# A change to a kernel

A Trainium2 kernel in Tile for eight cores. Each change is traced through the code before it is run; then its result is given, and at the end why.

## The inputs

From the reference program:

~~~python
kernel_name = 'mk_conv_seq_d1_conv_nchw256_86b073'
~~~

The reference program's inputs, by name, type and shape, before any split over the cores:

~~~text
x: bfloat16 [32, 256, 56, 56]
L0_conv_w1: bfloat16 [128, 128, 3, 3]
L0_conv_w2: bfloat16 [128, 128, 3, 3]
L0_conv_bn1_gamma: bfloat16 [128]
L0_conv_bn1_beta: bfloat16 [128]
L0_conv_bn1_mean: bfloat16 [128]
L0_conv_bn1_var: bfloat16 [128]
L0_conv_bn2_gamma: bfloat16 [128]
L0_conv_bn2_beta: bfloat16 [128]
L0_conv_bn2_mean: bfloat16 [128]
L0_conv_bn2_var: bfloat16 [128]
L0_conv_move0_bias: bfloat16 [128]
L0_conv_move1_bias: bfloat16 [128]
~~~

## The kernel

This version passes the check below.

~~~python
from concourse import mybir, bass
from concourse.libnrt import PhysicalAddress, logical_to_physical_core_id
from concourse.kernels.custom_comms.operand import get_peer_info
from concourse.masks import make_identity
BF = mybir.dt.bfloat16
F32 = mybir.dt.float32
OP = mybir.AluOpType
ACTF = mybir.ActivationFunctionType
EPS = 1e-5
NI = 4
HW = 56 * 56
CH = HW // 2
NCHUNK = 7 + 3 * NI
SLOTS = 4
ROWS = 7
G = 56 // ROWS
N = ROWS * 56
def input_shard_spec():
    return {}
def addr(arm, lg):
    return PhysicalAddress.from_phys(
        logical_to_physical_core_id(lg, arm.node_id_4), node_id=arm.node_id_4
    )
def kernel(tc, ins, outs):
    nc = tc.nc
    out = outs[0]
    x = ins["x"]
    ov = out.rearrange("(s k) (j f) h w -> k f j s (h w)", k=NI, f=4)
    pid = nc.sync.partition_id()
    root = pid == 0
    with (
        tc.sbuf_pool(name="const", bufs=1) as cst,
        tc.sbuf_pool(name="data", bufs=1) as dat,
        tc.sbuf_pool(name="work", bufs=3) as wk,
        tc.sbuf_pool(name="landp", bufs=SLOTS) as lp,
        tc.psum_pool(name="ps", bufs=5) as pp,
        tc.psum_pool(name="pss", bufs=1) as pss,
    ):
        A = [dat.tile([128, HW], BF, name=f"a{k}") for k in range(NI)]
        X2 = [[dat.tile([128, CH], BF, name=f"x2{k}{h}") for h in range(2)] for k in range(NI)]
        PT = [(0, 0, CH // 2), (0, CH // 2, CH)] + [(k, 0, CH) for k in range(1, NI)]
        PU = [dat.tile([128, c1_ - c0], BF, name=f"pu{t}") for t, (_, c0, c1_) in enumerate(PT)]
        BA = [dat.tile([128, 58, 58], BF, name=f"ba{k}") for k in range(2)]
        BX = [dat.tile([128, 58, 58], BF, name=f"bx{k}") for k in range(2)]
        FA = dat.tile([128, HW], BF, name="fa")
        FX = dat.tile([128, CH], BF, name="fx")
        ident = cst.tile([128, 128], BF, name="ident")
        prm = cst.tile([8, 128], BF, name="prm")
        prb = cst.tile([2, 128], BF, name="prb")
        pub = cst.tile([128, 2], BF, name="pub")
        w1r = cst.tile([128, 1152], BF, name="w1r")
        w2r = cst.tile([128, 1152], BF, name="w2r")
        xf = x.rearrange("b c h w -> b c (h w)")
        worker, feeder = pid != 0, pid == 1
        apid = nc.scalar.partition_id()
        aroot, aworker = apid == 0, apid != 0
        def own(k, lo, hi, p=pid):
            return xf[bass.ds(p * NI + k, 1), lo:hi, :].rearrange("o c f -> (o c) f")
        def half(h):
            return slice(CH * h, CH * h + CH)
        def load_pu(t, q=nc.sync, p=pid, **kw):
            k, c0, c1_ = PT[t]
            src = own(k, 192, 256, p).rearrange("c (h f) -> (c h) f", h=2)
            q.dma_start(out=PU[t][:], in_=src[:, c0:c1_], **kw)
        def load_x2(k, q=nc.sync, p=pid, **kw):
            for h in range(2):
                q.dma_start(out=X2[k][h][64:128, :], in_=own(k, 128, 192, p)[:, half(h)], **kw)
        def vec(n):
            return ins["L0_conv_" + n].rearrange("(o c) -> o c", o=1)
        bu0 = ins["L0_conv_move0_bias"].rearrange("(c h o) -> c h o", h=1, o=1)[64:128]
        bo1 = ins["L0_conv_move1_bias"].rearrange("(c h t) -> c h t", h=1, t=2)[:, :, 1:2]
        w2v = ins["L0_conv_w2"].rearrange("(j t) i h w -> t j (i h w)", t=2)
        def bias_p(p):
            nc.vector.tensor_scalar(p, p, pubf[:, 0:1], pubf[:, 1:2], OP.add, OP.add)
        def bias_x2(k, h):
            p = X2[k][h][64:128, :]
            nc.vector.tensor_scalar(p, p, b0x, None, OP.add)
        def border(t):
            nc.vector.memset(t[:, 0:1, :], 0.0)
            nc.vector.memset(t[:, 57:58, :], 0.0)
            nc.vector.memset(t[:, 1:57, 0:1], 0.0)
            nc.vector.memset(t[:, 1:57, 57:58], 0.0)
        pubf = cst.tile([128, 2], F32, name="pubf")
        def signs1():
            wb = cst.tile([128, 9, 128], BF, name="wb")
            i = w1r[:].rearrange("p (c k) -> p k c", k=9)
            nc.vector.tensor_scalar(wb[:], i, 0.0, 0.5, OP.is_ge, OP.subtract)
            return wb
        def signs2(wb, k):
            o = wb[:].rearrange("p k (t j) -> p k t j", t=2)
            i = w2r[:].rearrange("p (j t k) -> p k t j", t=2, k=9)
            nc.vector.tensor_scalar(o[:, k], i[:, k], 0.0, 0.5, OP.is_ge, OP.subtract)
        def turn(wb):
            pt = pss.tile([128, 2, 8, 128], BF, name="pt")
            ptf = pt[:].rearrange("p a b c -> p (a b) c")
            for k in range(9):
                nc.tensor.transpose(ptf[:, k], wb[:, k], ident[:])
            return ptf
        def copy_out(ptf, nm):
            wT = cst.tile([128, 9, 128], BF, name=f"wT{nm}")
            nc.vector.tensor_copy(wT[:, 0:5], ptf[:, 0:5])
            nc.scalar.copy(wT[:, 5:9], ptf[:, 5:9])
            return wT
        def binarize(dst, src, r0, r1):
            nc.vector.tensor_scalar(
                dst[:, 1 + r0 : 1 + r1, 1:57],
                src.rearrange("p (h w) -> p h w", w=56),
                0.0, 0.5, OP.is_ge, OP.subtract,
            )
        def binarize_a(k, h):
            binarize(BA[k % 2], A[k][:, half(h)], 28 * h, 28 * h + 28)
        b0x = b1e = s1 = c1 = s2 = c2 = hi1 = lo1 = w1T = w2T = None
        def conv(wT, src, g):
            ps = pp.tile([128, ROWS, 56], F32, name="ps")
            for k in range(9):
                dy, dx = divmod(k, 3)
                nc.tensor.matmul(
                    ps[:], lhsT=wT[:, k], rhs=src[:, ROWS * g + dy : ROWS * g + dy + ROWS, dx : dx + 56],
                    start=(k == 0), stop=(k == 8),
                )
            return ps
        gp = nc.gpsimd
        SYNC = mybir.DependencyInfo(mybir.DependencyClass.Sync, mybir.DependencyReason.DATA)
        def route(src, dst):
            i = get_peer_info(src, dst)
            return i.peer_pid, i.peer_routing_id, i.peer_dma_mask
        def arms():
            for arm in gp.switch_core_id(n=256):
                r = arm.logical % 8
                yield arm, r, [addr(arm, arm.logical - r + q) for q in range(8)]
        def signal(sem, local, arm, to, release):
            p, rid, mask = route(arm.pa, to)
            gp.remote_sem_update(sem, local, p, rid, mask & -mask, release=release)
        def transfer(dst, src, sem, local, arm, to):
            p, rid, mask = route(arm.pa, to)
            gp.remote_dma(dst, src, sem, local, p, rid, mask)
            return mask.bit_count()
        def top_up(sem, n):
            if n:
                gp.sem_inc(sem, n)
        slots = []
        told, outs_, now, issued, seen = (
            tc.alloc_semaphore(n) for n in ("told", "out", "now", "issued", "seen")
        )
        ends = {told: 0, outs_: 0}
        def credit():
            i = len(slots)
            land = lp.tile([128, 7, CH], BF, name="land")
            cr = tc.alloc_semaphore(f"credit{i}")
            slots.append((land, cr))
            ends[told] += 7
            with tc.tile_critical(name=f"credit{i}", done={(now, 1): [land[:]]}):
                gp.clobber_nop([gp.lower_ap(land[:])])
                gp.sem_inc(now, 1)
                for arm, r, peers in arms():
                    if r == 0:
                        for q in range(1, 8):
                            signal(cr, told, arm, peers[q], [land[:]])
                    else:
                        top_up(told, 7)
        stores = []
        def store(land, parts):
            done = []
            for dst, src in parts:
                d = nc.sync.dma_start(out=dst, in_=src, cond=root)
                if len(stores) >= 2:
                    for e in stores[-2]:
                        tc.add_manual_dep(d.ins, e.ins.name, SYNC)
                done.append(d)
            stores.append(done)
        sent = [0]
        def send(tile, pieces, parts):
            i = sent[0]
            sent[0] += 1
            while SLOTS <= len(slots) < min(i + 2, NCHUNK):
                credit()
            land, cr = slots[i]
            got = tc.alloc_semaphore(f"got{i}")
            out_ = outs_
            n = len(pieces)
            ends[out_] += 16 * n
            with tc.tile_critical(
                name=f"send{i}", done={(issued, 1): [land[:], tile[:]]}
            ):
                gp.clobber_nop([gp.lower_ap(land[:])])
                gp.keepalive_nop([gp.lower_ap(src) for _, _, src in pieces])
                for arm, r, peers in arms():
                    if r:
                        if cr is not None:
                            gp.wait_ge(cr, 1)
                        m = 0
                        for p0, p1, src in pieces:
                            w = src.shape[-1]
                            m += transfer(land[p0:p1, r - 1, 0:w], src, got, out_, arm, peers[0])
                        top_up(out_, 16 * n - m)
                        top_up(got, 80 * n)
                    else:
                        top_up(out_, 16 * n)
                gp.sem_inc(issued, 1)
            with tc.tile_critical(name=f"arrived{i}", done={(seen, 1): [land[:]]}):
                nc.sync.clobber_nop([nc.sync.lower_ap(land[:])])
                nc.sync.wait_ge(got, 80 * n)
                nc.sync.sem_inc(seen, 1)
            store(land, parts(land))
        fsem = {}
        def staged(k):
            if k == "p":
                return [FA[:, half(0)], FA[:, half(1)], FX[:]]
            if k == 2:
                return [A[3][:], X2[3][0][64:128, :], X2[3][1][64:128, :]]
            return [FA[:], FX[0:64, :], FX[64:128, :]]
        def stage_tiles(k):
            return [A[3][:], X2[3][0][:], X2[3][1][:]] if k == 2 else [FA[:], FX[:]]
        def fed_parts(k):
            if k == "p":
                return [p[:] for p in PU[2:]]
            return [A[k][:], X2[k][0][64:128, :], X2[k][1][64:128, :]]
        def fed_tiles(k):
            if k == "p":
                return [p[:] for p in PU[2:]]
            return [A[k][:], X2[k][0][:], X2[k][1][:]]
        def feed(k):
            got, out_, done = (tc.alloc_semaphore(f"f{n}{k}") for n in ("got", "out", "issued"))
            fsem[k] = got, out_
            dst, src = fed_parts(k), staged(k)
            with tc.tile_critical(name=f"feed{k}", done={(done, 1): fed_tiles(k) + stage_tiles(k)}):
                gp.clobber_nop([gp.lower_ap(d) for d in dst])
                gp.keepalive_nop([gp.lower_ap(d) for d in src])
                for arm, r, peers in arms():
                    if r == 1:
                        assert 48 == sum(transfer(d, f, got, out_, arm, peers[0]) for d, f in zip(dst, src))
                    else:
                        top_up(out_, 48)
                    if r:
                        top_up(got, 48)
                gp.sem_inc(done, 1)
        def fed(k):
            met = tc.alloc_semaphore(f"fed{k}")
            with tc.tile_critical(name=f"fed{k}", done={(met, 1): fed_tiles(k)}):
                gp.clobber_nop([gp.lower_ap(d) for d in fed_parts(k)])
                gp.wait_ge(fsem[k][0], 48)
                gp.sem_inc(met, 1)
        def free(k):
            left = tc.alloc_semaphore(f"free{k}")
            with tc.tile_critical(name=f"free{k}", done={(left, 1): stage_tiles(k)}):
                nc.sync.clobber_nop([nc.sync.lower_ap(t) for t in staged(k)])
                nc.sync.wait_ge(fsem[k][1], 48)
                nc.sync.sem_inc(left, 1)
        def stage(k):
            a, lo, hi = staged(k)
            nc.sync.dma_start(out=a, in_=xf[k, 0:128, :], cond=feeder)
            for h, d in enumerate((lo, hi)):
                nc.sync.dma_start(out=d, in_=xf[k, 128:192, half(h)], cond=feeder)
        def load(k):
            nc.sync.dma_start(out=A[k][:], in_=own(k, 0, 128), cond=worker)
            load_x2(k, cond=worker)
        def st(dst, src):
            nc.sync.dma_start(out=dst, in_=src, cond=root)
        def stage_p():
            for k, d in enumerate(staged("p")):
                src = xf[k + 1, 192:256, :].rearrange("c (h f) -> (c h) f", h=2)
                nc.sync.dma_start(out=d, in_=src, cond=feeder)
        def send_p(t, lo, hi):
            k, c0, _ = PT[t]
            ok = ov[k, 3].rearrange("c s (h f) -> c h s f", h=2)
            def parts(land):
                return [(ok[:, h, 1:, c0 + lo : c0 + hi], land[h::2, :, 0 : hi - lo]) for h in range(2)]
            send(PU[t], [(0, 128, PU[t][:, lo:hi])], parts)
        def own_p(t):
            k, c0, c1_ = PT[t]
            ok = ov[k, 3].rearrange("c s (h f) -> c h s f", h=2)
            for h in range(2):
                st(ok[:, h, 0, c0:c1_], PU[t][h::2, :])
        def send_q(k):
            def parts(land):
                return [(ov[k, 1][:, 1:, half(h)], land[64 * h : 64 * h + 64]) for h in range(2)]
            a = A[k]
            send(a, [(64 * h, 64 * h + 64, a[64:128, half(h)]) for h in range(2)], parts)
            st(ov[k, 1][:, 0, :], a[64:128, :])
        def send_r(k, h):
            x2 = X2[k][h]
            def parts(land):
                return [(ov[k, 2 * q][:, 1:, half(h)], land[64 * q : 64 * q + 64]) for q in range(2)]
            send(x2, [(0, 128, x2[:])], parts)
            for q in range(2):
                st(ov[k, 2 * q][:, 0, half(h)], x2[64 * q : 64 * q + 64, :])
        def evict(ps, s, c):
            t = wk.tile([128, N], F32, name="t")
            nc.scalar.activation(
                t[:], ps[:].rearrange("p h w -> p (h w)"), ACTF.Identity, bias=c[:], scale=s[:]
            )
            return t
        def conv1(k, hook=None, ready=()):
            a, bx = A[k], BX[k % 2]
            ready = list(ready)
            for g in range(G):
                cs = slice(N * g, N * g + N)
                x2 = X2[k][g // (G // 2)][:, N * (g % (G // 2)) : N * (g % (G // 2)) + N]
                t = evict(ready.pop(0) if ready else conv(w1T, BA[k % 2], g), s1, c1)
                nc.vector.tensor_tensor(a[:, cs], t[:], a[:, cs], OP.add)
                nc.vector.tensor_scalar(x2[0:64], a[0:64, cs], 1.0, -1.0, OP.min, OP.max)
                nc.vector.tensor_scalar(
                    a[64:128, cs], a[64:128, cs], hi1[64:128], lo1[64:128], OP.min, OP.max
                )
                binarize(bx, x2, ROWS * g, ROWS * g + ROWS)
                if hook:
                    hook(g)
        def conv2(k, hook=None):
            bx = BX[k % 2]
            for g in range(G):
                x2 = X2[k][g // (G // 2)][:, N * (g % (G // 2)) : N * (g % (G // 2)) + N]
                t = evict(conv(w2T, bx, g), s2, c2)
                nc.vector.tensor_tensor(x2, t[:], x2, OP.add)
                nc.vector.tensor_scalar(x2, x2, 1.0, -1.0, OP.min, OP.max)
                if g == G // 2 - 1:
                    send_r(k, 0)
                if hook:
                    hook(g)
            send_r(k, 1)
        with tc.manual_schedule():
            for _ in range(SLOTS):
                slots.append((lp.tile([128, 7, CH], BF, name="land"), None))
            lands = [land[:] for land, _ in slots]
            for q, v in enumerate((bu0, bo1)):
                v = v.broadcast_to((64, 2, 1))
                nc.gpsimd.dma_start(out=pub[:, q : q + 1], in_=v)
            make_identity(nc, ident[:])
            hello = tc.alloc_semaphore("hello")
            ends[hello] = 7
            ends[told] += 1
            with tc.tile_critical(name="open", done={(now, 1): lands}):
                gp.clobber_nop([gp.lower_ap(t) for t in lands])
                gp.sem_inc(now, 1)
                for arm, r, peers in arms():
                    if r:
                        signal(hello, told, arm, peers[0], lands)
                        top_up(hello, 7)
                    else:
                        top_up(told, 1)
            nc.scalar.dma_start(
                out=w1r[:], in_=ins["L0_conv_w1"].rearrange("o i h w -> o (i h w)")
            )
            load_pu(0)
            load_pu(1)
            for h in range(2):
                nc.sync.dma_start(out=A[0][:, half(h)], in_=own(0, 0, 128)[:, half(h)])
            def load_w2(**kw):
                for t in range(2):
                    nc.scalar.dma_start(out=w2r[64 * t : 64 * t + 64, :], in_=w2v[t], **kw)
            load_x2(0, nc.scalar, apid, cond=aroot)
            load_w2(cond=aroot)
            for i, n in enumerate(["move0_bias", "move1_bias"]):
                nc.scalar.dma_start(out=prb[i : i + 1, :], in_=vec(n))
            def load_bn(m, base):
                for i, n in enumerate(["gamma", "beta", "mean", "var"]):
                    nc.gpsimd.dma_start(out=prm[base + i : base + i + 1, :], in_=vec(f"bn{m}_{n}"))
            load_bn(1, 0)
            for t in PU[2:]:
                nc.vector.memset(t[:], 0.0)
            nc.vector.memset(FA[:], 0.0)
            nc.vector.memset(FX[:], 0.0)
            border(BA[0])
            nc.vector.tensor_copy(pubf[:], pub[:])
            bias_p(PU[0][:])
            bias_p(PU[1][:])
            wb1 = signs1()
            binarize_a(0, 0)
            w1T = copy_out(turn(wb1), "1")
            binarize_a(0, 1)
            load_pu(2, nc.scalar, apid, cond=aworker)
            load_x2(0, nc.scalar, apid, cond=aworker)
            load_pu(3, nc.scalar, apid, cond=aworker)
            load_w2(cond=aworker)
            load_pu(4, nc.scalar, apid, cond=aworker)
            own_p(0)
            own_p(1)
            send_p(0, 0, 392)
            send_p(0, 392, 784)
            load_bn(2, 4)
            send_p(1, 0, 784)
            bias_p(PU[2][:])
            stage(1)
            load(1)
            send_p(2, 0, 784)
            first = [conv(w1T, BA[0], g) for g in range(2)]
            pq = pss.tile([128, 6, 16], F32, name="pq")
            pr2 = prm[:].rearrange("r (j t) -> r t j", t=2)
            prb2 = prb[:].rearrange("r (j t) -> r t j", t=2)
            def columns(q, c0, rows, lo, hi):
                nc.tensor.matmul(
                    pq[0:64, q, c0 : c0 + rows], lhsT=lo, rhs=ident[0:rows, 0:rows], start=True, stop=True
                )
                nc.tensor.matmul(
                    pq[64:128, q, c0 : c0 + rows], lhsT=hi, rhs=ident[0:rows, 0:rows], start=True, stop=True
                )
            bl, bu, be, bo = prb[:, 0:64], prb[:, 64:128], prb2[:, 0], prb2[:, 1]
            for q, h in enumerate((bu, bo, bl, be)):
                columns(q, 0, 2, h, h)
            bv = cst.tile([128, 4, 2], F32, name="bv")
            nc.vector.tensor_copy(bv[:], pq[:, 0:4, 0:2])
            b0x, b1e = bv[64:128, 2, 0:1], bv[64:128, 3, 1:2]
            pq2 = pss.tile([128, 6, 16], F32, name="pq")
            pq = pq2
            columns(4, 0, 8, prm[:, 0:64], prm[:, 64:128])
            columns(5, 0, 8, pr2[:, 0], pr2[:, 1])
            pv = cst.tile([128, 2, 8], F32, name="pv")
            nc.vector.tensor_copy(pv[:], pq[:, 4:6, 0:8])
            sd = cst.tile([128, 2], F32, name="sd")
            for q in range(2):
                nc.vector.tensor_scalar(sd[:, q : q + 1], pv[:, q, 4 * q + 3 : 4 * q + 4], EPS, None, OP.add)
            nc.scalar.activation(sd[:], sd[:], ACTF.Sqrt)
            nc.vector.reciprocal(sd[:], sd[:])
            def bn_vectors(q, nm):
                inv = cst.tile([128, 1], F32, name=f"inv{nm}")
                s = cst.tile([128, 1], F32, name=f"s{nm}")
                c = cst.tile([128, 1], F32, name=f"c{nm}")
                gamma, beta, mean = (pv[:, q, 4 * q + i : 4 * q + i + 1] for i in range(3))
                nc.vector.tensor_tensor(inv[:], gamma, sd[:, q : q + 1], OP.mult)
                nc.vector.tensor_scalar(s[:], inv[:], 4.0, None, OP.mult)
                nc.vector.tensor_tensor(c[:], mean, inv[:], OP.mult)
                nc.vector.tensor_tensor(c[:], beta, c[:], OP.subtract)
                return s, c
            s1, c1 = bn_vectors(0, "1")
            s2, c2 = bn_vectors(1, "2")
            hi1 = cst.tile([128, 1], F32, name="hi1")
            lo1 = cst.tile([128, 1], F32, name="lo1")
            nc.vector.memset(hi1[0:64], 1.0)
            nc.vector.memset(lo1[0:64], -1.0)
            nc.vector.tensor_scalar(hi1[64:128], b1e, 1.0, None, OP.add)
            nc.vector.tensor_scalar(lo1[64:128], b1e, -1.0, None, OP.add)
            nc.vector.tensor_tensor(c1[64:128], c1[64:128], b1e, OP.add)
            border(BX[0])
            for h in range(2):
                bias_x2(0, h)
            feed(1)
            send_p(2, 784, CH)
            load(2)
            bias_p(PU[3][:])
            send_p(3, 0, CH)
            stage(2)
            wb2 = cst.tile([128, 9, 128], BF, name="wb2")
            turned = []
            def first_hook(g):
                if g == 5:
                    turned.append(copy_out(turn(wb2), "2"))
                if g == 1:
                    bias_p(PU[4][:])
                    send_p(4, 0, CH)
                    fed(1)
                    free(1)
                    stage(3)
                if g == 3:
                    border(BA[1])
                    border(BX[1])
                if g < 3:
                    for k in range(3 * g, 3 * g + 3):
                        signs2(wb2, k)
            def prepare(k):
                def hook(g):
                    if g in (2, 4):
                        binarize_a(k, g // 2 - 1)
                    if g in (5, 6):
                        bias_x2(k, g - 5)
                return hook
            conv1(0, first_hook, first)
            w2T = turned[0]
            send_q(0)
            feed(2)
            def second_hook(g):
                prepare(1)(g)
                if g == 6:
                    fed(2)
            conv2(0, second_hook)
            free(2)
            load(3)
            conv1(1, prepare(2))
            send_q(1)
            feed(3)
            conv1(2)
            send_q(2)
            fed(3)
            free(3)
            stage_p()
            bias_p(FA[:])
            bias_p(FX[:])
            conv2(1, prepare(3))
            conv1(3)
            send_q(3)
            feed("p")
            conv2(2)
            fed("p")
            for t in range(2, 5):
                own_p(t)
            conv2(3)
            fin = tc.alloc_semaphore("fin")
            with tc.tile_critical(name="fin", done={(fin, 1): [FA[:], FX[:]]}):
                gp.keepalive_nop([gp.lower_ap(FA[:]), gp.lower_ap(FX[:])])
                for sem, n in [*ends.items()] + [(fsem[k][1], 48) for k in fsem]:
                    gp.wait_ge(sem, n)
                gp.sem_inc(fin, 1)
~~~

## The check

Each version is built for the chip and then run in the instruction-level simulator with its race detector on. The run must end, and the outputs must be finite and agree with the reference within bounds. A version can fail by a data race, a semaphore race, a deadlock, NaN or inf, wrong values, a read of memory that it has not written, or a refusal by the build. The simulator fills memory that was never written with NaN and refuses most reads of bytes that still belong to an earlier tile. Tile gives a tile its slot at its first write; tiles of one tag take their slots in the order in which the code first writes them, while other ready work may be reordered; a deadlock over slots is found when the kernel is built.

## Change 1, to the kernel above

~~~diff
--- before.py
+++ after.py
@@ -355,18 +355,17 @@
                 for i, n in enumerate(["gamma", "beta", "mean", "var"]):
                     nc.gpsimd.dma_start(out=prm[base + i : base + i + 1, :], in_=vec(f"bn{m}_{n}"))
             load_bn(1, 0)
-            for t in PU[2:]:
-                nc.vector.memset(t[:], 0.0)
-            nc.vector.memset(FA[:], 0.0)
-            nc.vector.memset(FX[:], 0.0)
             border(BA[0])
             nc.vector.tensor_copy(pubf[:], pub[:])
             bias_p(PU[0][:])
             bias_p(PU[1][:])
+            nc.vector.memset(PU[2][:], 0.0)
             wb1 = signs1()
             binarize_a(0, 0)
+            nc.vector.memset(PU[3][:], 0.0)
             w1T = copy_out(turn(wb1), "1")
             binarize_a(0, 1)
+            nc.vector.memset(PU[4][:], 0.0)
             load_pu(2, nc.scalar, apid, cond=aworker)
             load_x2(0, nc.scalar, apid, cond=aworker)
             load_pu(3, nc.scalar, apid, cond=aworker)
@@ -376,8 +375,10 @@
             own_p(1)
             send_p(0, 0, 392)
             send_p(0, 392, 784)
+            send_p(1, 0, 784)
             load_bn(2, 4)
-            send_p(1, 0, 784)
+            nc.gpsimd.memset(FA[:], 0.0)
+            nc.gpsimd.memset(FX[:], 0.0)
             bias_p(PU[2][:])
             stage(1)
             load(1)
@@ -432,11 +433,11 @@
             border(BX[0])
             for h in range(2):
                 bias_x2(0, h)
-            feed(1)
             send_p(2, 784, CH)
             load(2)
             bias_p(PU[3][:])
             send_p(3, 0, CH)
+            feed(1)
             stage(2)
             wb2 = cst.tile([128, 9, 128], BF, name="wb2")
             turned = []
~~~

### Trace

1. The diff by hunk.
- Hunk 1: the memsets of `PU[2]`, `PU[3]`, `PU[4]` stay on VectorE but are spread among `bias_p`, `signs1`, `binarize_a` and `copy_out`. The memsets of `FA` and `FX` leave this place.
- Hunk 2: `send_p(1, 0, 784)` (chunk 2) goes ahead of `load_bn(2, 4)`. `FA` and `FX` are now zeroed by `nc.gpsimd.memset` after it, before `stage(1)`.
- Hunk 3: `feed(1)` moves from before `send_p(2, 784, CH)` (chunk 4) to after `send_p(3, 0, CH)` (chunk 5). No semaphore, tag or shape changes.

2. `PU[2:]`. Is every zero written before the conditional load and the first read? The three memsets precede `load_pu(2, nc.scalar, apid, cond=aworker)` in code, as do all three loads' sources of order. On the root the load is skipped and `bias_p(PU[2][:])` reads zeros; on workers the load overwrites them. Both writers and readers are tile accesses, so the waits are generated. `PU[4]` is zeroed after `binarize_a(0, 1)`, which needs `A[0]`, loaded unconditionally on sync. The scalar queue waits for VectorE there, and VectorE needs `w1T`'s half `nc.vector.tensor_copy`, which depends on PE only. No cycle.

3. `FA` and `FX` on GpSimd. Operand legality: SBUF, bf16, [128, 3136] and [128, 1568]; the Trainium skill lists memset among that engine's ordinary operations and bars it only from PSUM. First access of `FA` after the move: `stage(1)`, a sync DMA with `cond=feeder`, which follows in code. Nothing between the old place and the new one reads `FA` or `FX`.

4. Can `stage(1)` on sync and the memset on the Pool queue block each other? Pool order: open, `load_bn(1, 0)`, chunks 0, 1, 2, `load_bn(2, 4)`, the two memsets, then credit 4 and chunk 3. Chunks 0 to 2 have `cr` None, so `gp.wait_ge(cr, 1)` is not emitted. The loop `while SLOTS <= len(slots) < min(i + 2, NCHUNK)` at i=2 is 4 < 4, false, so no credit precedes the memsets. They need only `PU[0]`, `PU[1]` and fresh `land` tiles. Sync order: arrived 0, 1, 2 with stores, then `stage(1)`. Arrived 2 on the root needs seven peers' chunk 2, which waits for nothing from the root. Both queues advance.

5. Do cores that skip `stage(1)` get the zeros safely at `bias_p(FA[:])`? Sync waits for the Pool memset before the conditional DMA; `feed(1)` waits for that DMA; `free(1)`, `stage(3)` and `stage_p()` follow by tile dependencies on `FA` and `FX`. VectorE reads only after that chain. The Q7 warning about consecutive Pool instructions concerns Pool reads of another core's partitions; the feeder's `remote_dma` from `FA` has the waited-for `stage(1)` DMA in between.

6. `load_bn(2, 4)` after chunk 2. It writes `prm` rows 4 to 7, read by `columns(4, 0, 8, ...)` much later. The order is still write, then read, through a tracked tile.

7. `feed(1)` after chunk 5. Does chunk 4 or 5 need anything that `feed(1)` gives? Chunk 4 waits credit 4, raised on the root in the send of i=3 (4 < 5). Chunk 5 waits credit 5, raised in i=4 (5 < 6). In i=5 the root makes credit 6, which reuses the `land` slot of chunk 2 and waits for its stores. Those stores need arrived 2, from sends with no credit. None of these touches `A[1]`, `X2[1]` or `fsem[1]`.

8. Sync side of the same move. Root sync: arrived 4, stores, `load(2)`, arrived 5, stores, `stage(2)`. Arrived 5 needs the feeder's chunk 5, which now comes before its `feed(1)` and cannot wait behind it. `load(2)` writes `A[2]` and `X2[2]`, `stage(2)` writes `A[3]` and `X2[3]`; `feed(1)` writes `A[1]` and `X2[1]` from `FA`, `FX`. They are disjoint.

9. Could the feeder's remote write meet an earlier root access to `A[1]` or `X2[1]`? On the root `load(1)` is skipped, and the first compute on them is in `conv2(0, second_hook)`, after `fed(1)` waits for 48. The feeder now passes two credits from the root before feeding, so it is held back more than before.

10. Consumers: `fed(1)` and `free(1)` are in `first_hook` at g == 1, after the new place of `feed(1)`, so `fsem[1]` exists. Counts: got 48, out 48, on a pair of semaphores of their own; the feeder's `top_up(got, 48)` is local. `fin` waits on the same totals.

11. Weighing: no fault was met. The riskiest new access is the Pool memset of `FA` ahead of a sync DMA into it; `stage(1)` as the tracked next writer, with no credit wait ahead of the memset, closes it. The forecast is that the version passes.

Verdict before the run: it passes the check (chance of passing: 90 in 100).

### Result

The version passed the check.

## Why change 1 passed

A near version read memory that it had not written, or went out of bounds:

~~~text
concourse.bass_interp.WorkerFailure: Worker process crashed during simulation: 1 (exit code 1)
Worker 1 raised RuntimeError: Attempt to read data for sbuf tensor pu2_128 (id: 20) accessed memory that's uninitialized
~~~

From that version to this one:

~~~diff
--- before.py
+++ after.py
@@ -360,8 +360,11 @@
             bias_p(PU[0][:])
             bias_p(PU[1][:])
+            nc.vector.memset(PU[2][:], 0.0)
             wb1 = signs1()
             binarize_a(0, 0)
+            nc.vector.memset(PU[3][:], 0.0)
             w1T = copy_out(turn(wb1), "1")
             binarize_a(0, 1)
+            nc.vector.memset(PU[4][:], 0.0)
             load_pu(2, nc.scalar, apid, cond=aworker)
             load_x2(0, nc.scalar, apid, cond=aworker)
@@ -373,6 +376,8 @@
             send_p(0, 0, 392)
             send_p(0, 392, 784)
+            send_p(1, 0, 784)
             load_bn(2, 4)
-            send_p(1, 0, 784)
+            nc.gpsimd.memset(FA[:], 0.0)
+            nc.gpsimd.memset(FX[:], 0.0)
             bias_p(PU[2][:])
             stage(1)
~~~

The version holds because each of the five tiles whose zeroing the change moves, `PU[2]`, `PU[3]`, `PU[4]`, `FA` and `FX`, is still zeroed on every core before it is read.

The easiest place to break is `PU[2]`. `load_pu(2, nc.scalar, apid, cond=aworker)` skips the root, yet `bias_p(PU[2][:])` runs on all cores. The line that keeps this right is `nc.vector.memset(PU[2][:], 0.0)`, now placed before `wb1 = signs1()`; its siblings for `PU[3]` and `PU[4]` also precede their loads.

The near version lacks these three lines and stops with "Attempt to read data for sbuf tensor pu2_128" at uninitialized memory. The message names the tensor, not the reader or writer. The reader is likely `bias_p(PU[2][:])` on the core that skips the load; how "Worker 1" maps to a core is not printed. The rule that unwritten memory may as a rule not be read comes from the check and the message.

`FA` and `FX` have the same shape: `stage(1)` writes them only under `cond=feeder`, while `bias_p(FA[:])` and `bias_p(FX[:])` run everywhere. The near version lacks those memsets too, but it stops at `pu2_128`; a failure on `FA` or `FX` is not run. Here `nc.gpsimd.memset(FA[:], 0.0)` and its `FX` twin stand before `stage(1)`.

On a chip. No chip run of this version is shown, and a pass in the simulator leaves that open.

The trace in hindsight. Step 2 decided it: the root skips the load and reads zeros, which is the near version's fault closed. Steps 3 and 5 did the same for `FA` and `FX`.

The recount agrees: 4 < 4 fails at chunk 2, so no credit precedes the Pool memsets; credits 4 and 5 are raised in the sends of i=3 and i=4; credit 6 reuses the slot of chunk 2.

The pass settles, for the simulator, that the Pool memset and the later `feed(1)` give neither a race nor a deadlock. Steps 2 and 5 rest on Tile ordering a memset, a conditional DMA and a reader of one tile. No step rested on left-out lines.

To carry over. When a change moves the zeroing of tiles that are later filled by DMAs with `cond=`, check on the cores that skip the DMA that the zeroing still stands before the first unconditional read, for each tile by name.
